# A change to a kernel

A Trainium2 kernel in raw Bass. Each change is traced through the code before it is run; then its result is given, and at the end why.

## The inputs

From the reference program:

~~~python
kernel_name = 'mk_adaln_attn_ffn_d2_seqx_r4_b45e8d'
~~~

The reference program's inputs, by name, type and shape:

~~~text
x: float32 [4, 512, 256]
cond_64: float32 [4, 64]
fside_16xSxS_0: float32 [16, 512, 512]
mask_BxS_bf1: bool [4, 512]
mask_BxS_bk0: bool [4, 512]
L0_cond_g_norm: float32 [256]
L0_cond_Wq: float32 [256, 1024]
L0_cond_Wkv: float32 [256, 128]
L0_cond_q_scale: float32 [64]
L0_cond_k_scale: float32 [64]
L0_cond_null_attn_bias: float32 [16]
L0_cond_w0: float32 [1, 256]
L0_cond_b0: float32 [256]
L0_cond_g0: float32 [256]
L0_cond_w1: float32 [256, 256]
L0_cond_b1: float32 [256]
L0_cond_g1: float32 [256]
L0_cond_w2: float32 [256, 16]
L0_cond_b2: float32 [16]
L0_cond_Wout: float32 [1024, 256]
L0_cond_g_out: float32 [256]
L0_attn_wq: float32 [256, 256]
L0_attn_wk: float32 [256, 256]
L0_attn_wv: float32 [256, 256]
L0_attn_wo: float32 [256, 256]
L0_cond2_wt: float32 [8, 256]
L0_cond2_wg: float32 [8, 64]
L0_cond2_w_gate: float32 [8, 256, 128]
L0_cond2_w_up: float32 [8, 256, 128]
L0_cond2_w_down: float32 [8, 128, 256]
L0_cond2_sw_gate: float32 [256, 256]
L0_cond2_sw_up: float32 [256, 256]
L0_cond2_sw_down: float32 [256, 256]
L0_ffn_w1_w: float32 [1024, 256]
L0_ffn_w1_s: float32 [1024]
L0_ffn_w2_w: float32 [1024, 256]
L0_ffn_w2_s: float32 [1024]
L0_ffn_h1_w: float32 [1024, 1024]
L0_ffn_h1_s: float32 [1024]
L0_ffn_h2_w: float32 [1024, 1024]
L0_ffn_h2_s: float32 [1024]
L0_ffn_w3_w: float32 [256, 1024]
L0_ffn_w3_s: float32 [256]
L1_cond_g_in: float32 [256]
L1_cond_null_attn_bias: float32 [16]
L1_cond_Wq: float32 [256, 1024]
L1_cond_Wkv: float32 [256, 128]
L1_cond_Wo: float32 [1024, 256]
L1_cond_g_out: float32 [256]
L1_attn_wq: float32 [256, 256]
L1_attn_bq: float32 [256]
L1_attn_wk: float32 [256, 256]
L1_attn_bk: float32 [256]
L1_attn_wv: float32 [256, 256]
L1_attn_bv: float32 [256]
L1_attn_wo: float32 [256, 256]
L1_attn_bo: float32 [256]
L1_cond2_wt: float32 [8, 256]
L1_cond2_wg: float32 [8, 64]
L1_cond2_w_gate: float32 [8, 256, 128]
L1_cond2_w_up: float32 [8, 256, 128]
L1_cond2_w_down: float32 [8, 128, 256]
L1_cond2_sw_gate: float32 [256, 256]
L1_cond2_sw_up: float32 [256, 256]
L1_cond2_sw_down: float32 [256, 256]
L1_ffn_attention_mask: float32 [4, 1, 1024, 1024]
L1_ffn_position_ids: int32 [4, 1024]
L1_ffn_router_w: float32 [256, 1]
L1_ffn_router_b: float32 [1]
L1_ffn_wq: float32 [256, 256]
L1_ffn_wk: float32 [256, 256]
L1_ffn_wv: float32 [256, 256]
L1_ffn_wo: float32 [256, 256]
L1_ffn_w1: float32 [256, 1024]
L1_ffn_w2: float32 [1024, 256]
L1_ffn_ln1: float32 [256]
L1_ffn_ln2: float32 [256]
~~~

## The kernel

This version passes the check below. Parts that the changes do not touch are left out, as marked.

~~~python
from contextlib import ExitStack
import numpy as np
import concourse.bass as bass
from concourse import mybir
ALU = mybir.AluOpType
ACT = mybir.ActivationFunctionType
AX = mybir.AxisListType
F32 = mybir.dt.float32
BF16 = mybir.dt.bfloat16
U8 = mybir.dt.uint8
F32R = mybir.dt.float32r
I32 = mybir.dt.int32
U32 = mybir.dt.uint32
P = 128
B = 4
S = 512
NT = S // P
D = 256
DC = D // P
H = 16
DH = 64
INNER = H * DH
MC = INNER // P
# ... lines 24 to 37 left out
        self.engine, self.sem, self.n = engine, sem, 0
# ... lines 39 to 44 left out
        self.banks, self.at = banks, {}
# ... lines 46 to 49 left out
        self.at[item] = (k, turn)
# ... lines 51 to 57 left out
    def emptied(self, item):
        return self.free[self.at[item][0]]
# ... lines 60 to 80 left out
SET = MC // SETS
def quarters(x):
    return x.rearrange("p t (j c) -> p t j c", j=4)
def cond_tiles(nc, ctx, layer):
    sb = lambda n, s, d=F32: ctx.enter_context(nc.sbuf_tensor(f"ca{layer}_" + n, s, d))
    if layer == 0:
        w = {"wq": sb("wq", [P, DC, INNER]), "wkv": sb("wkv", [P, DC, 2 * DH]), "wo": sb("wo", [P, MC, D])}
    else:
        room = {"gate": sb("gate", [P, DC, NX, EW]), "up": sb("up", [P, DC, NX, EW]), "down": sb("down", [P, NX, D])}
        flat = {n: room[n][:, :, :, :].rearrange("p c e m -> p (c e m)") for n in ("gate", "up")}
        down = room["down"][:, :, :].rearrange("p e d -> p (e d)")
        cut = lambda x, lo, n, rows: x[:, lo:lo + n].rearrange("p (r k) -> p r k", r=rows)
        w = {"room": room, "wq": cut(flat["gate"], 0, DC * INNER, DC), "wo": cut(flat["up"], 0, MC * D, MC),
             "wkv": cut(down, 0, DC * 2 * DH, DC),
             "mv": sb("mv", [P, B * NT, 2]), "rstd": sb("rstd", [P, B * NT]), "ve": sb("ve", [P, B * NT]),
             "st": sb("st", [P, NT, 6]),
             "scratch": {"prod": down[:, 256:256 + INNER], "selectors": cut(down, 256 + INNER, MC * P, MC)}}
# ... lines 98 to 104 stand in the diff
    return w
def load_cond(sp, a, w, tmp, sm):
    pre = "L1_cond_"
    def load(dst, src):
        sp.dma_start(dst, src).then_inc(sm["cw_in"], 16)
    load(w["kn"][:, :], a["cond_64"][0:1, :].to_broadcast([P, DH]))
    for half in range(2):
        part = slice(half * DH, half * DH + DH)
        load(w["vn"][part, :], a["cond_64"][1:2, :].rearrange("o d -> d o"))
    load(w["nb"][:, :], a[pre + "null_attn_bias"].unsqueeze(0).to_broadcast([P, H]))
    load(w["g_in"][:, :], a[pre + "g_in"])
    load(w["g_out"][:, :], a[pre + "g_out"])
    load(w["upper"][:, :], a["c_upper"])
    load(tmp["selectors"][:, :, :], a["c_of_head"])
    load(w["wq"][:, :, :], a[pre + "Wq"].rearrange("(c p) n -> p c n", p=P))
    load(w["wkv"][:, :, :], a[pre + "Wkv"].rearrange("(c p) n -> p c n", p=P))
    load(w["wo"][:, :, :], a[pre + "Wo"].rearrange("(c p) n -> p c n", p=P))
def prepare_cond(dve, w, tmp, sm):
# ... lines 123 to 128 stand in the diff
    dve.tensor_copy(w["of_head"][:, :, :], tmp["selectors"][:, :, :])
    link(dve.tensor_scalar(w["kn"][:, :], w["kn"][:, :], DH ** -0.5, None, ALU.mult))
    for c in range(DC):
        link(key_products(dve, w, prod, c))
        link(key_sums(dve, w, prod, c))
def spread_null_value(engine, w):
    for half in range(2):
        part = slice(half * DH, half * DH + DH)
        for s in range(SETS):
            o = 66 * s + half
            ins = engine.tensor_copy(w["vnb"][part, o:o + 61:20], w["vn"][part, :].to_broadcast([DH, SET]))
    return ins
def key_products(engine, w, prod, c):
    return engine.tensor_tensor(prod.rearrange("p (h d) -> p h d", d=DH), w["wq"][:, c, :].rearrange("p (h d) -> p h d", d=DH),
                                w["kn"][:, :].unsqueeze(1).to_broadcast([P, H, DH]), ALU.mult)
def key_sums(dve, w, prod, c):
    for s in range(SETS):
        ins = dve.tensor_reduce(w["wn"][:, c, :].rearrange("p (j c) -> p j c", j=4)[:, :, 2 * s:2 * s + 2],
                                prod[:, 512 * s:512 * s + 512].rearrange("p (j e d) -> p j e d", j=4, d=DH), AX.X, ALU.add)
    return ins
def table_tiles(pr, pt, Q1):
# ... lines 150 to 159 left out
    r.update(w1=take(1, DC, D), w2=take(1, DC, H), tab=take(1, NPOS)[0:H], b2=take(1, 1)[0:H])
    r.update(st=take(1, NP, 6), mv=take(1, NP, 2), ve=take(1, NP), rstd=take(1, NP))
    r.update(xst=take(1, B * NT, 6), xve=take(1, B * NT), square=take(1, DH))
    r.update(prod0=take(2, INNER), prod1=take(2, INNER), selectors=take(2, MC, P))
# ... lines 164 to 167 left out
COND_SEMS = ("ca_chain ca_in ca_toep ca_bias0 ca_bias1 ca_bias2 ca_bias3 ca_bias4 ca_bias5 ca_bias6 ca_bias7 ca_mask ca_B ca_zero ca_var ca_std ca_xn ca_S ca_D ca_X ca_sq "
# ... lines 169 to 171 left out
def cond_attention(nc, env, w, layer, later=None, gated=None):
    L0 = layer == 0
    X, PS, ident, a, hTs = env["X"], env["PS"], env["ident"], env["dram"], env["hTs"]
    U = MC * NT
    N = B * U
    with ExitStack() as ctx:
        sb = lambda n, s, d=F32: ctx.enter_context(nc.sbuf_tensor(f"cb{layer}_" + n, s, d))
        sm = Sems(ctx, nc, COND_SEMS + (TABLE_SEMS if L0 else ""))
        m8, mk = sb("m8", [P, B, S], U8), sb("mk", [P, 2, 10 * P])
        if L0:
            mv, rstd = sb("mv", [P, B * NT, 2]), sb("rstd", [P, B * NT])
        else:
            st, ve, mv, rstd = w["st"], w["ve"], w["mv"], w["rstd"]
        ost, omv, ove, orstd = sb("ost", [P, NT, 6]), sb("omv", [P, NT, 2]), sb("ove", [P, NT]), sb("orstd", [P, NT])
        xn, ob = sb("xn", [P, NT, D]), sb("ob", [P, NT, D])
        QT = (gated["room"] if L0 else sb("QT0", [P, MC, S]), sb("QT1", [P, MC, S]))
        kT = sb("kT", [P, 2, S])
        kv, kd = sb("kv", [P, 2, NT, 2 * DH]), sb("kd", [P, NT, 2, DH])
        sneg, nm, rs = (sb(n, [P, 2, NT, H]) for n in ("sneg", "nm", "rs"))
        pn, rden, cpn = (sb(n, [P, NT, H]) for n in ("pn", "rden", "cpn"))
        rd, rh, rl = sb("rd", [P, NT, P]), sb("rh", [P, S], F32R), sb("rl", [P, S], F32R)
        pr, pt = sb("pr", [P, 2, 2, S]), sb("pt", [P, 2, NT, S])
# ... lines 194 to 200 stand in the diff
                   "key_rows": of_raw(3, 1)[0:NB + 1]}
# ... lines 202 to 208 stand in the diff
        packed = lambda t: P * t * (t + 1) // 2
        xnT = lambda b, c: hTs[:, b * DC + c, :]
        def at(v):
            b, u = divmod(v, U)
            return b, u, u // NT, u % NT
        def first(v):
            return L0 and v < U
        def biases(v, e):
            b, u, m, t = at(v)
            return sc[:, v % 3, e, 0:width(t)] if L0 else bias[:, m % 2, e, packed(t):packed(t) + width(t)]
        def tensor_program(pe):
            def turn_x(b, c):
                bank = ring.put(pe, ("x", b, c))
                pe.wait_ge(sm["ca_xn"], b + 1 if L0 else b)
                for t in range(NT):
                    ins = pe.transpose(PS[:, bank, t * P:t * P + P], xn[:, t, c * P:c * P + P], ident)
# ... lines 225 to 256 left out
            def query_squares(b, s):
                bank = ring.put(pe, ("ss", b, s))
                pe.wait_ge(sm["ca_sq"], MC * b + SET * (s + 1))
# ... lines 260 to 263 left out
            def turn_squares(b):
                bank = ring.put(pe, ("nT", b))
                ring.wait_emptied(pe, ("ss", b, 1))
                for t in range(NT):
                    ins = pe.transpose(PS[:, bank, t * P:t * P + P], nr[:, t * P:t * P + P], ident)
# ... lines 269 to 280 left out
            def turn_null(b):
                bank = ring.put(pe, ("cT", b))
# ... lines 283 to 285 left out
                ins.then_inc(ring.filled(("cT", b)), 1)
            def scores(v):
# ... lines 288 to 293 left out
                for e in range(2):
                    if v >= 2:
                        pe.wait_ge(sm["ca_D"], 2 * (v - 2) + e + 1)
                    part = slice(DH * e, DH * e + DH)
                    ins = pe.matmul(PS[:, 2 * (v % 2) + e, 0:n], QT[b % 2][part, m, t * P:t * P + P],
                                    kT[part, b % 2, 0:n], start=True, stop=True, tile_position=(DH * e, 0))
# ... lines 300 to 308 left out
            def values(b, m):
# ... lines 310 to 314 left out
                for j in range(NT):
                    for e in range(2):
                        part = slice(DH * e, DH * e + DH)
                        ins = pe.matmul(PS[part, bank, j * P:S], kv[:, b % 2, j, DH:2 * DH], pt[:, e, j, j * P:S],
                                        start=(j == 0), stop=(j == NT - 1), tile_position=(0, DH * e))
                ins.then_inc(ring.filled(("O", b, m)), 1)
            def project_out(b, t):
                bank = ring.put(pe, ("out", b, t))
                if t == 0:
                    ring.wait_emptied(pe, ("cT", b))
                for m in range(MC):
# ... lines 326 to 329 left out
                pe.matmul(PS[:, bank, 0:D], cT[:, t * P:t * P + P], w["vw"][:, :], start=False,
# ... lines 331 to 366 left out
            def null_value():
                bank = ring.put(pe, "vw")
                pe.wait_ge(sm["cw_o"], 16 * 2)
                pe.wait_ge(sm["cw_vnb"], 1)
                for m in range(MC):
                    ins = pe.matmul(PS[0:H, bank, 0:D], w["vnb"][:, m * H:m * H + H], w["wo"][:, m, :], start=(m == 0),
                                    stop=(m == MC - 1))
                ins.then_inc(ring.filled("vw"), 1)
# ... lines 375 to 381 left out
            if L0:
# ... lines 383 to 397 left out
                for m in range(SET, MC):
# ... lines 399 to 411 left out
            else:
                banks = [ring.put(pe, ("x", 0, c)) for c in range(DC)]
                for t in range(NT):
                    pe.wait_ge(sm["ca_x0"], t + 1)
                    for c, bank in enumerate(banks):
                        ins = pe.transpose(PS[:, bank, t * P:t * P + P], xn[:, t, c * P:c * P + P], ident)
# ... lines 418 to 423 left out
                for m in range(SET, MC):
# ... lines 425 to 428 left out
            for v in range(N):
# ... lines 430 to 433 left out
                if t == 0 and v:
                    values(*divmod(v // NT - 1, MC))
                turn(v)
                if L0 and v < MC - 2:
                    spread(("bc", 0, v + 2), v + 2, ("rn", 0))
                if L0 and v == MC:
# ... lines 440 to 474 left out
            values(B - 1, MC - 1)
            turn_rows(("rd", B - 1), 2 * B if L0 else B)
            turn_null(B - 1)
            for m in range(MC):
# ... lines 479 to 492 left out
        def vector_program(dve):
            link = Chain(dve, sm["ca_chain"])
            def normalise_x(b):
                for t in range(NT):
                    i = b * NT + t
                    ins = dve.tensor_scalar(xn[:, t, :], X[:, i, :], mv[:, i, 0:1], rstd[:, i:i + 1], ALU.subtract, ALU.mult)
# ... lines 499 to 506 left out
            def keys_values(b):
# ... lines 508 to 512 left out
                k = kv[:, b % 2, :, 0:DH]
                if L0:
                    link(dve.tensor_tensor(k2[:, :, :], k, k, ALU.mult))
                    dve.tensor_reduce(ks[:, :], k2[:, :, :], AX.X, ALU.add).then_inc(sm["ca_ks"], 1)
                else:
                    dve.tensor_scalar(kd[:, :, :, :], k.unsqueeze(2).to_broadcast([P, NT, 2, DH]), DH ** -0.5, None,
                                      ALU.mult).then_inc(sm["ca_kd"], 1)
            def scaled_keys(b):
# ... lines 521 to 523 left out
                link(dve.tensor_tensor(k2[:, :, :], kv[:, b % 2, :, 0:DH], ks[:, :].unsqueeze(2).to_broadcast([P, NT, DH]),
                                       ALU.mult))
                for e in range(2):
                    ins = dve.tensor_tensor(kd[:, :, e, :], k2[:, :, :],
                                            w["qr"][:, 0, :].unsqueeze(1).to_broadcast([P, NT, DH]), ALU.mult)
# ... lines 529 to 532 left out
            def null_scores(b):
# ... lines 534 to 537 left out
                else:
                    dve.scalar_tensor_tensor(out=sneg[:, b % 2], in0=dots, scalar=-1.0,
                                             in1=w["nb"][:, :].unsqueeze(1).to_broadcast([P, NT, H]), op0=ALU.mult,
# ... lines 541 to 545 left out
            def query_squares(b, s):
                bank = ring.take(dve, ("ss", b, s))
                if s == 0:
                    dve.tensor_copy(nr[:, :], PS[:, bank, :]).then_inc(ring.emptied(("ss", b, s)), 1)
                else:
                    ring.wait_emptied(dve, ("ss", b, 0))
                    dve.tensor_tensor(nr[:, :], nr[:, :], PS[:, bank, :], ALU.add).then_inc(ring.emptied(("ss", b, s)), 1)
# ... lines 553 to 556 left out
            def query_norms(b):
# ... lines 558 to 562 left out
                link(dve.tensor_tensor(sneg[:, b % 2], sneg[:, b % 2],
                                       w["nb"][:, :].unsqueeze(1).to_broadcast([P, NT, H]), ALU.add))
# ... lines 565 to 685 left out
            if L0:
# ... lines 687 to 730 left out
                dve.wait_ge(sm["ca_zero"], 1)
# ... lines 732 to 739 left out
                dve.wait_ge(sm["ca_zero"], 2)
                dve.wait_ge(sm["cw_s"], 16 * 5)
                spread_null_value(dve, w).then_inc(sm["cw_vnb"], 1)
            else:
# ... lines 744 to 752 left out
                for m in range(SET, MC):
                    queries(0, m)
                turn_keys(0)
                dve.wait_ge(sm["ca_zero"], 1)
            biased(0)
            biased(1)
            for v in range(N):
# ... lines 760 to 765 left out
                if L0 and v < MC - 2:
# ... lines 767 to 815 left out
            for m in range(MC):
                spread(("rb", B - 1, m), ("O", B - 1, m), B - 1, m)
            for t in range(NT):
                last_stats(t)
                last_normalised(t)
            if later:
                dve.wait_ge(env["loads"]["kw_in"], 12 * 16)
                dve.tensor_tensor(later["bkp"][:, :, :], later["bk"][:, :].unsqueeze(2).to_broadcast([P, CH, 2]),
                                  later["parity"][:, :].unsqueeze(1).to_broadcast([P, CH, 2]), ALU.mult)
                link(dve.tensor_tensor(later["bvh"][:, :], later["bv"][0:H * NT, :], later["head_rows"][:, :], ALU.mult))
            turn_h(B - 1, 0)
            if L0:
                for c in range(DC):
                    block_sums(B - 1, c)
        def pool_program(pool):
# ... lines 831 to 836 stand in the diff
                pool.tensor_scalar(part, m8[:, b, 0:width(t)], 0.0, NEG, ALU.is_equal,
                                   ALU.mult).then_inc(sm["ca_mask"], 1)
                pool.wait_ge(sm["ca_mask"], 2 * (NT * b + t) + 1)
                own = part[:, t * P:t * P + P]
                pool.tensor_tensor(own, own, env["causal"], ALU.add).then_inc(sm["ca_mask"], 1)
            if L0:
                for t in range(2):
                    mask(0, t)
                pool.wait_ge(sm["cw_kn"], 1)
                pool.wait_ge(sm["cw_q"], 16 * 2)
                for c in range(DC):
                    key_products(pool, w, r[f"prod{c}"], c).then_inc(sm["cw_prod"], 1)
                pool.wait_ge(sm["cw_s"], 16 * 5)
                pool.tensor_copy(w["of_head"][:, :, :], r["selectors"]).then_inc(sm["cw_sel"], 1)
                pool.tensor_scalar(w["nb"][:, :], w["nb"][:, :], -1.0, None, ALU.mult).then_inc(sm["cw_sel"], 1)
# ... lines 852 to 856 left out
            for v in range(N):
# ... lines 858 to 866 left out
                else:
                    pool.wait_ge(sm[f"ca_bias{NT * (m % 2) + t}"], 32 * ((MC * b + m) // 2 + 1))
# ... lines 869 to 877 left out
        def scalar_program(act):
            def queries(b, m):
# ... lines 880 to 885 left out
                act.activation(QT[b % 2][:, m, :], PS[:, bank, :], ACT.Copy).then_inc(ring.emptied(("q", b, m)), 1)
# ... lines 887 to 903 left out
                        ring.wait_filled(act, ("p", v - 2, e))
                    act.activation(pr[:, v % 2, e, 0:n], biases(v, e), ACT.Exp, bias=nm[:, b % 2, t, k:k + 1], scale=-1.0,
                                   accum_out=rs[:, b % 2, t, k:k + 1]).then_inc(sm["ca_X"], 1)
            def move(v, e):
                b, u, m, t = at(v)
                bank = ring.take(act, ("p", v, e))
                act.activation(pt[:, e, 0:t + 1, t * P:t * P + P],
                               PS[:, bank, 0:width(t)].rearrange("p (j k) -> p j k", k=P),
                               ACT.Copy).then_inc(ring.emptied(("p", v, e)), 1)
            def values(b, m):
                bank = ring.take(act, ("O", b, m))
                act.activation(QT[b % 2][:, m, :], PS[:, bank, :], ACT.Copy).then_inc(ring.emptied(("O", b, m)), 1)
            def null_exponential(b):
                act.wait_ge(sm["ca_pd"], b + 1)
# ... lines 918 to 924 stand in the diff
            def out_root(b):
                act.wait_ge(sm["ca_ovar"], b + 1)
                act.activation(ove[:, :], ove[:, :], ACT.Sqrt).then_inc(sm["ca_ostd"], 1)
            def turn_x(b, c):
                bank = ring.take(act, ("x", b, c))
                act.activation(xnT(b, c), PS[:, bank, :], ACT.Copy,
                               scale=w["g_in"][:, c:c + 1]).then_inc(ring.emptied(("x", b, c)), 1)
            if not L0:
                turn_x(0, 1)
                act.wait_ge(sm["ca_var"], 1)
                act.activation(ve[:, (B - 1) * NT:], ve[:, (B - 1) * NT:], ACT.Sqrt).then_inc(sm["ca_std"], 1)
            def hidden_root(layer):
                act.wait_ge(sm["rp_var"], layer + 1)
                act.activation(r["ve"], r["ve"], ACT.Sqrt).then_inc(sm["rp_std"], 1)
# ... lines 939 to 943 left out
            def move_hidden(layer):
                act.wait_ge(sm["rp_tr"], layer + 1)
                act.activation(r["hT"][:, 1, :], PS[:, 2:4, :].rearrange("p a b -> p (a b)")[:, 0:NPOS],
                               ACT.Copy).then_inc(sm["rp_ev2"], 1)
            if L0:
# ... lines 949 to 965 left out
                for m in range(SET, MC):
                    queries(0, m)
                    if m == MC - 2:
# ... lines 969 to 976 left out
                act.activation(kv[:, 1, :, :], PS[:, bank, :].rearrange("p (t d) -> p t d", t=NT),
                               ACT.Copy).then_inc(ring.emptied(("kv", 1)), 1)
            exponential(0)
            for v in range(N):
                b, u, m, t = at(v)
                last, more = b > 0, b + 1 < B
                if v + 1 < N:
                    exponential(v + 1)
                if L0 and more and u == 12:
                    key_root(b + 1)
                if L0 and more and u == 24:
                    query_roots(b + 1)
                if t == 0 and v:
                    values(*divmod(v // NT - 1, MC))
                move(v, 0)
                if t < NT - 1:
# ... lines 993 to 999 stand in the diff
                    turn_null(b - 1)
                if last and 10 <= u <= 13:
                    project_out(b - 1, u - 10)
                if L0 and more and 13 <= u <= 16:
                    queries(b + 1, u - 13)
                if L0 and more and 18 <= u <= 21:
                    queries(b + 1, u - 14)
                if last and u == 15:
                    out_root(b - 1)
            null_exponential(B - 1)
            values(B - 1, MC - 1)
            turn_null(B - 1)
            for t in range(NT):
                project_out(B - 1, t)
# ... lines 1014 to 1016 left out
            act.activation(hTs[:, (B - 1) * DC + 1, :], PS[:, bank, :], ACT.Copy,
# ... lines 1018 to 1020 left out
        def sync_program(sp):
# ... lines 1022 to 1028 left out
            if L0:
# ... lines 1030 to 1037 left out
                load("cw_kv", w["kn"][:, :], a["cond_64"][0:1, :].to_broadcast([P, DH]))
                load("cw_kv", w["qr"][:, 0, :], a["L0_cond_q_scale"].unsqueeze(0).to_broadcast([P, DH]))
                load("cw_kv", w["qr"][:, 1, :], a["L0_cond_k_scale"].unsqueeze(0).to_broadcast([P, DH]))
# ... lines 1041 to 1051 left out
                load("cw_s", w["nb"][:, :], a["L0_cond_null_attn_bias"].unsqueeze(0).to_broadcast([P, H]))
                for half in range(2):
                    load("cw_s", w["vn"][half * DH:half * DH + DH, :], a["cond_64"][1:2, :].rearrange("o d -> d o"))
# ... lines 1055 to 1061 left out
                for m in range(MC):
# ... lines 1063 to 1068 left out
            for v in range(N):
# ... lines 1070 to 1075 left out
                if v == 2 * NT - 1:
                    load_chunked(sp, a, later, env["loads"])
# ... lines 1078 to 1089 left out
def gated_tiles(nc, ctx):
    sb = lambda n, s, d=F32: ctx.enter_context(nc.sbuf_tensor("ga_" + n, s, d))
    room = sb("room", [P, MC, S])
# ... lines 1093 to 1127 left out
def gated_attention(nc, env, w):
    X, PS, ident, hTs = env["X"], env["PS"], env["ident"], env["hTs"]
    UNITS = 2 * NT
    LAST = UNITS * GROUPS
    with ExitStack() as ctx:
        sb = lambda n, s, d=F32: ctx.enter_context(nc.sbuf_tensor("gb_" + n, s, d))
        sm = Sems(ctx, nc, GATED_SEMS)
# ... lines 1135 to 1149 left out
        ring = Ring(sm, "r", (4, 5, 7))
# ... lines 1151 to 1528 left out
        def scalar_program(act):
            def key_rows():
                bank = ring.take(act, "rows")
                for k in range(3):
                    ins = act.activation(ks[:, k, :], PS[:, bank, :], ACT.Copy)
                ins.then_inc(ring.emptied("rows"), 1)
            def project(p, name):
# ... lines 1536 to 1538 left out
                act.activation(staged[name], PS[:, bank, :], ACT.Copy, scale=0.25 if name == "wq" else 1.0)\
                   .then_inc(ring.emptied((name, p)), 1)
            def first_pair(name):
                act.activation(staged[name], PS[:, FIRST_PAIR[name], :], ACT.Copy, scale=0.25 if name == "wq" else 1.0)\
                   .then_inc(sm["gt_first"], 1)
            def gate_rows(n):
                bank = ring.take(act, ("gate", n))
                if n == 0:
                    for g in range(HC):
                        part = slice(32 * g, 32 * g + AD)
                        ins = act.activation(qs[part, 0, :], PS[part, bank, :], ACT.Copy, scale=0.25)
                else:
                    ins = act.activation(qs[:, n % 3, :], PS[:, bank, :], ACT.Copy, scale=0.25)
                ins.then_inc(ring.emptied(("gate", n)), 1)
            def project_values(b, k):
# ... lines 1554 to 1557 left out
                act.activation(Vt[:, b % 2, 2 * k:2 * k + 2, :], PS[:, bank, :].rearrange("p (t d) -> p t d", t=2), ACT.Copy)
                for o in range(2):
                    part = slice(64 * o, 64 * o + 64)
                    ins = act.activation(Vb[part, b % 2, 2 * k:2 * k + 2, :, o, :], src[part], ACT.Copy)
# ... lines 1562 to 1574 left out
            def denominators(n):
# ... lines 1576 to 1578 left out
                act.activation(dn[:, :], PS[:, bank, :], ACT.Copy).then_inc(ring.emptied(("den", n)), 1)
            def turn_factors(c):
# ... lines 1581 to 1583 left out
                act.activation(RS[:, :], PS[:, bank, :], ACT.Copy).then_inc(ring.emptied(("R", c)), 1)
# ... lines 1585 to 1711 left out
CR = 32 + NE
# ... lines 1713 to 1715 left out
    sb = lambda n, s, d=F32: ctx.enter_context(nc.sbuf_tensor(f"ex{layer}_" + n, s, d))
# ... lines 1717 to 1743 left out
    sb = lambda n, s, d=F32: ctx.enter_context(nc.sbuf_tensor("ff_" + n, s, d))
# ... lines 1745 to 1769 left out
def expert_layer(nc, env, layer, wr, sel, later=None, out=None):
    L0 = layer == 0
    X, PS, ident, a = env["X"], env["PS"], env["ident"], env["dram"]
    with ExitStack() as ctx:
        sb = lambda n, s, d=F32: ctx.enter_context(nc.sbuf_tensor(f"eb{layer}_" + n, s, d))
        sm = Sems(ctx, nc, EXPERT_SEMS + (FFN_SEMS if L0 else CHOICE_SEMS))
        w = expert_tiles(nc, ctx, layer, later["room"] if L0 else None, env["small"])
# ... lines 1777 to 1780 left out
        comb, cT = sb("comb", [P, NT, CR]), sb("cT", [CR, S], F32R)
        if L0:
# ... lines 1783 to 1785 left out
            tmp = later["scratch"]
# ... lines 1787 to 1815 left out
        mixed, ya, yb = Ring(sm, "m", (7,) if L0 else (7, 3)), Ring(sm, "y", (0,)), Ring(sm, "z", (1,))
        late = None if L0 else Ring(sm, "l", (2, 4, 5, 6))
        at = lambda item: late if item in late.at else mixed
        norm_at = lambda q, k: {(3, 0): 5, (2, 1): 6}.get((q, k), 2 * q + k)
        wide = lambda v: v[:, :].unsqueeze(2).to_broadcast([P, NT, NE])
        with nc.Block() as block:
            def tensor_program(pe):
# ... lines 1823 to 1842 left out
                def turn_weights(b):
                    bank = mixed.put(pe, ("cT", b))
# ... lines 1845 to 1847 left out
                    ins.then_inc(mixed.filled(("cT", b)), 1)
# ... lines 1849 to 1861 left out
                def spread(b, e):
                    bank = spreads.put(pe, ("spread", b, e))
                    if e == 0:
                        mixed.wait_emptied(pe, ("cT", b))
                        if b == 0:
                            pe.wait_ge(sm["ex_rowof"], 1)
                    pe.matmul(PS[:, bank, :], w["row_of"][:, e, :], cT[:, :], start=True,
# ... lines 1869 to 1983 left out
                def null_values():
                    bank = mixed.put(pe, "vw")
                    pe.wait_ge(sm["cw_vnb"], 1)
                    for m in range(MC):
                        ins = pe.matmul(PS[0:H, bank, 0:D], later["vnb"][:, m * H:m * H + H], later["wo"][:, m, :],
                                        start=(m == 0), stop=(m == MC - 1))
                    ins.then_inc(mixed.filled("vw"), 1)
# ... lines 1991 to 2266 left out
            def vector_program(dve):
# ... lines 2268 to 2313 left out
                def copy_weights(b):
                    bank = mixed.take(dve, ("cT", b))
                    dve.tensor_copy(cT[:, :], PS[0:CR, bank, :]).then_inc(sm["ex_rounded"], 1)
                    dve.wait_ge(sm["ex_rounded"], b + 1)
                    dve.tensor_tensor(cT[32:CR, :], PS[32:CR, bank, :], cT[32:CR, :].bitcast(F32),
                                      ALU.subtract).then_inc(mixed.emptied(("cT", b)), 1)
# ... lines 2320 to 2445 left out
                def row_statistics(b):
                    for t in range(NT):
                        ins = dve.bn_stats(later["st"][:, t, :], X[:, b * NT + t, :])
                    stats(ins)
                    for t in range(NT):
                        ins = dve.bn_aggr(later["mv"][:, b * NT + t, :], later["st"][:, t, :])
                    stats(ins)
                    dve.tensor_scalar_add(later["ve"][:, b * NT:b * NT + NT], later["mv"][:, b * NT:b * NT + NT, 1], EPS)\
# ... lines 2454 to 2597 left out
                for b in range(B if L0 else 0):
# ... lines 2599 to 2616 left out
                            route_first(b + 1)
                        elif more and m == 2:
                            route_second(b + 1)
                        elif more and m == 3:
                            route_end(b + 1)
                        elif more and m == 6:
                            copy_weights(b + 1)
                        if b and m == 7:
                            row_statistics(b - 1)
                    first_sums(b, 1, 1)
                    third_sum(b, 1, 1)
                    strassen(b)
                    if not more:
                        prepare_cond(dve, later, tmp, sm)
# ... lines 2631 to 2637 stand in the diff
                    add_out(b, 1)
                for b in range(0 if L0 else B):
                    more, q = b + 1 < B, b - 2
                    for e in range(NX):
                        products(b, e)
                        if e == 0:
                            copy_weights(b)
                        if 1 <= e <= NE:
                            weighted(b, e - 1)
                        if b == 0 and e == 8:
                            angles()
                        if b > 1 and e == 0:
                            turn_normed(q, 0)
                        if b and e == 1:
# ... lines 2652 to 2728 left out
            def scalar_program(act):
                def copy_x(b):
                    bank = mixed.take(act, ("x", b, 0))
                    act.activation(xT[:, b % 2, 0, :], PS[:, bank, :], ACT.Copy).then_inc(mixed.emptied(("x", b, 0)), 1)
# ... lines 2733 to 2735 left out
                def gate_copy(b, e):
# ... lines 2737 to 2739 left out
                    act.activation(gs[:, e % 2, :], PS[:, bank, :], ACT.Copy).then_inc(gates.emptied(("gate", b, e)), 1)
                def copy_y(b):
                    bank = yb.take(act, ("down", b))
                    act.activation(yT[:, 1, :], PS[:, bank, :], ACT.Copy).then_inc(yb.emptied(("down", b)), 1)
# ... lines 2744 to 2756 left out
                def strassen(b, step):
                    for x in range(2):
# ... lines 2759 to 2764 left out
                        act.activation(sa[:, n % 2, :], PS[:, bank, :], ACT.Copy).then_inc(gates.emptied(("P1", n)), 1)
# ... lines 2766 to 2773 left out
                def copy_rows(b, half):
                    bank = mixed.take(act, ("rows", b, half))
                    act.activation(Y[:, b * NT + 2 * half:b * NT + 2 * half + 2, 0:D],
                                   PS[:, bank, :].rearrange("p (t d) -> p t d", d=D),
                                   ACT.Copy).then_inc(mixed.emptied(("rows", b, half)), 1)
                def mask_columns(b):
                    bank = mixed.take(act, ("A", b))
                    act.activation(A[:, :, :], PS[:, bank, 0:NT * R].rearrange("p (t r) -> p t r", t=NT),
                                   ACT.Copy).then_inc(mixed.emptied(("A", b)), 1)
                def turn_choice(b):
                    bank = mixed.take(act, ("ST", b))
                    act.activation(ST[:, b, :], PS[0:R, bank, :], ACT.Copy).then_inc(mixed.emptied(("ST", b)), 1)
                def chosen_mask(b):
                    bank = mixed.take(act, ("ms", b))
                    act.activation(ms[:, b, :], PS[0:R, bank, 0:R], ACT.Copy).then_inc(mixed.emptied(("ms", b)), 1)
# ... lines 2789 to 2796 left out
                def token_values(q):
                    item = ("v", q)
                    bank = at(item).take(act, item)
                    act.activation(V[:, :, 0:AD], PS[0:R, bank, 0:D].rearrange("p (h d) -> p h d", d=AD),
                                   ACT.Copy).then_inc(at(item).emptied(item), 1)
                def turn_queries(q):
                    item = ("qkT", q)
                    bank = at(item).take(act, item)
                    act.activation(qkT[:, :, :, :].rearrange("p k c r -> p (k c r)"), PS[:, bank, 0:2 * HC * R],
                                   ACT.Copy).then_inc(at(item).emptied(item), 1)
# ... lines 2807 to 2809 left out
                def turn_probabilities(q):
                    for half in range(2):
                        item = ("pT", q, half)
                        bank = at(item).take(act, item)
                        act.activation(pT[:, 8 * half:8 * half + 8, :].rearrange("p h r -> p (h r)"), PS[0:R, bank, 0:8 * R],
                                       ACT.Copy).then_inc(at(item).emptied(item), 1)
                def turn_mixed(q):
                    item = ("oT", q)
                    bank = at(item).take(act, item)
                    act.activation(oT[:, :], PS[:, bank, 0:DC * R], ACT.Copy).then_inc(at(item).emptied(item), 1)
# ... lines 2820 to 2840 left out
                if L0:
                    act.wait_ge(sm["cs_var"], B - 1)
                    done = later["ve"][:, 0:(B - 1) * NT]
# ... lines 2844 to 2936 left out
            def sync_program(sp):
                load_experts(sp, a, w, sm, layer)
                if L0:
# ... lines 2940 to 2942 left out
                    load_cond(sp, a, later, tmp, sm)
# ... lines 2944 to 2964 left out
def chunked_tiles(nc, ctx):
    sb = lambda n, s, d=F32: ctx.enter_context(nc.sbuf_tensor("cc_" + n, s, d))
    w = {"wq": sb("wq", [P, DC, D]), "wk": sb("wk", [P, DC, D]), "wv": sb("wv", [P, DC, D]),
         "wo": sb("wo", [P, DC, D]), "bq": sb("bq", [P, CH]), "bk": sb("bk", [P, CH]), "bv": sb("bv", [P, D]),
         "bo": sb("bo", [P, D]), "parity": sb("parity", [P, 2]), "group": sb("group", [P, HR]),
         "head_rows": sb("head_rows", [H * NT, D]), "later": sb("later", [P, NT, NT]),
         "bkp": sb("bkp", [P, CH, 2]), "bvh": sb("bvh", [H * NT, D])}
    return w
def load_chunked(sp, a, w, sm):
    for n in ("wq", "wk", "wv", "wo"):
        sp.dma_start(w[n][:, :, :], a["L1_attn_" + n].rearrange("(c p) n -> p c n", p=P)).then_inc(sm["kw_in"], 16)
    for n in ("bv", "bo"):
        sp.dma_start(w[n][:, :], a["L1_attn_" + n].unsqueeze(0).to_broadcast([P, D])).then_inc(sm["kw_in"], 16)
    for n in ("bq", "bk"):
        sp.dma_start(w[n][:, :], a["L1_attn_" + n]).then_inc(sm["kw_in"], 16)
    for n in ("parity", "group", "head_rows"):
# ... lines 2981 to 2987 stand in the diff
    VW = 32
    with ExitStack() as ctx:
        sb = lambda n, s, d=F32: ctx.enter_context(nc.sbuf_tensor("cd_" + n, s, d))
        sm = Sems(ctx, nc, CHUNKED_SEMS)
        q, k = sb("q", [P, 2, CH, S]), sb("k", [P, 2, CH, 2, S])
        V = sb("V", [P, 2, NT, H, VW])
        hm, hr = sb("hm", [P, B, DC, NT]), sb("hr", [P, B, DC, H, NT])
# ... lines 2995 to 3001 stand in the diff
        rden, O, OT = sb("rden", [P, H]), sb("O", [P, 2, NT, D]), sb("OT", [P, DC, S])
        turned = Ring(sm, "cc_t", (4, 5))
        mixed = Ring(sm, "cc_m", (6, 7))
        bt = lambda s: divmod(s, NT)
        with nc.Block() as block:
            @block.tensor
            def _(pe):
                def project(name, b, ch):
                    bank = mixed.put(pe, (name, b, ch))
                    for c in range(DC):
                        ins = pe.matmul(PS[:, bank, :], w["w" + name][:, c, ch * P:ch * P + P], hTs[:, b * DC + c, :],
                                        start=(c == 0), stop=(c == DC - 1))
                    ins.then_inc(mixed.filled((name, b, ch)), 1)
                def project_values(b, half):
# ... lines 3016 to 3030 left out
                def mean_values(b):
                    bank = mixed.put(pe, ("vm", b))
# ... lines 3033 to 3037 left out
                    ins.then_inc(mixed.filled(("vm", b)), 1)
# ... lines 3039 to 3049 left out
                def turn_chunk_weights(b):
                    bank = mixed.put(pe, ("aiT", b))
# ... lines 3052 to 3054 left out
                    ins.then_inc(mixed.filled(("aiT", b)), 1)
# ... lines 3056 to 3082 left out
                            pe.wait_ge(sm["cc_ones"], 2)
                    for i in range(HC):
                        turned.wait_emptied(pe, ("p", s, i))
                        for g in range(HC):
                            ins = pe.matmul(PS[32 * g:32 * g + 32, bank, i * P:i * P + P], V[:, b % 2, t, HC * i + g, :],
                                            pt[:, i, g * P:g * P + P], start=True, stop=True, tile_position=(0, 32 * g))
                    ins.then_inc(turned.filled(("A", s)), 1)
                def finish(s):
                    b, t = bt(s)
                    bank = mixed.put(pe, ("R", s))
                    turned.wait_emptied(pe, ("A", s))
                    for i in range(HC):
                        ins = pe.transpose(PS[:, bank, i * P:i * P + P], A[:, s % 2, i * P:i * P + P], ident)
                    ins.then_inc(mixed.filled(("R", s)), 1)
                    bank = mixed.put(pe, ("I", s))
                    mixed.wait_emptied(pe, ("aiT", b))
                    pe.wait_ge(sm["cc_vm"], b + 1)
                    pe.matmul(PS[:, bank, 0:D], aiT[:, b % 2, t * P:t * P + P], vm[:, b % 2, :], start=True,
                              stop=True).then_inc(mixed.filled(("I", s)), 1)
                def turn_out(b, c):
                    bank = mixed.put(pe, ("OT", b, c))
                    mixed.wait_emptied(pe, ("I", b * NT + NT - 1))
                    for t in range(NT):
                        ins = pe.transpose(PS[:, bank, t * P:t * P + P], O[:, b % 2, t, c * P:c * P + P], ident)
                    ins.then_inc(mixed.filled(("OT", b, c)), 1)
                def project_out(b, half):
                    bank = mixed.put(pe, ("out", b, half))
                    mixed.wait_emptied(pe, ("OT", b, 0))
                    mixed.wait_emptied(pe, ("OT", b, 1))
                    for e in range(2):
                        t = 2 * half + e
                        for c in range(DC):
                            ins = pe.matmul(PS[:, bank, e * D:e * D + D], OT[:, c, t * P:t * P + P], w["wo"][:, c, :],
                                            start=(c == 0), stop=(c == DC - 1))
# ... lines 3117 to 3169 left out
            def _(dve):
# ... lines 3171 to 3196 left out
                def chunk_scores(b):
                    bank = mixed.take(dve, ("si", b))
                    dve.tensor_tensor(si[:, :, :, :], PS[:, bank, 0:NT * H * NT].rearrange("p (t h j) -> p t h j", t=NT, j=NT),
                                      w["later"][:, :, :].unsqueeze(2).to_broadcast([P, NT, H, NT]),
                                      ALU.add).then_inc(mixed.emptied(("si", b)), 1)
                    mixed.wait_emptied(dve, ("si", b))
                    link(dve.tensor_reduce(mi[:, :, :], si[:, :, :, :], AX.X, ALU.max))
                    dve.tensor_tensor(si[:, :, :, :], si[:, :, :, :], mi[:, :, :].unsqueeze(3).to_broadcast([P, NT, H, NT]),
                                      ALU.subtract).then_inc(sm["cc_isub"], 1)
                def chunk_weights(b):
                    dve.wait_ge(sm["cc_iexp"], b + 1)
                    link(dve.tensor_reduce(ri[:, :, :], si[:, :, :, :], AX.X, ALU.add))
                    link(dve.reciprocal(ri[:, :, :], ri[:, :, :]))
                    if b:
                        mixed.wait_emptied(dve, ("aiT", b - 1))
                    dve.tensor_tensor(ai[:, :, :, :], si[:, :, :, :], ri[:, :, :].unsqueeze(3).to_broadcast([P, NT, H, NT]),
# ... lines 3213 to 3222 stand in the diff
                    if s >= 2:
                        dve.wait_ge(sm["cc_exp"], s - 1)
                    dve.tensor_tensor(sc[:, s % 2].rearrange("p g (i k) -> p (g i) k", k=P), s4,
                                      mx[:, :].unsqueeze(2).to_broadcast([P, H, P]), ALU.subtract).then_inc(sm["cc_sub"], 1)
                def finish(s):
                    b, t = bt(s)
                    bank = mixed.take(dve, ("R", s))
                    inside = PS[:, bank, :].rearrange("p (h d) -> p h d", d=VW)
                    ot = O[:, b % 2, t, :].rearrange("p (h d) -> p h d", d=AD)
                    link(dve.reciprocal(rden[:, :], inside[:, :, AD]))
                    dve.tensor_tensor(ot, inside[:, :, 0:AD], rden[:, :].unsqueeze(2).to_broadcast([P, H, AD]),
                                      ALU.mult).then_inc(mixed.emptied(("R", s)), 1)
                    mixed.wait_emptied(dve, ("R", s))
                    bank = mixed.take(dve, ("I", s))
# ... lines 3237 to 3279 left out
                            chunk_scores(b + 1)
                    elif t == 3 and more:
                        project_values(b + 1, 0)
                        project_values(b + 1, 1)
                        chunk_weights(b + 1)
                finish(N - 1)
                turn_out(B - 1, 0)
                turn_out(B - 1, 1)
                project_out(B - 1, 0)
                project_out(B - 1, 1)
            @block.gpsimd
            def _(pool):
                for n in range(2):
                    pool.memset(V[:, n], 0.0).then_inc(sm["cc_zero"], 1)
# ... lines 3294 to 3299 stand in the diff
                                 .to_broadcast([P, B * DC, H, NT])).then_inc(sm["cc_hr"], 1)
                for b in range(B):
                    xv = X[:, b * NT:b * NT + NT, :]
                    pool.tensor_tensor(xv, xv, w["bo"][:, :].unsqueeze(1).to_broadcast([P, NT, D]),
                                       ALU.add).then_inc(sm["cc_xbo"], 1)
            @block.scalar
            def _(act):
                def keys(b, ch):
                    bank = mixed.take(act, ("k", b, ch))
                    for e in range(2):
                        ins = act.activation(k[:, b % 2, ch, e, :], PS[:, bank, :], ACT.Identity,
                                             bias=w["bkp"][:, ch, e:e + 1], scale=w["parity"][:, e:e + 1])
                    ins.then_inc(mixed.emptied(("k", b, ch)), 1)
                def chunk_exponential(b):
# ... lines 3314 to 3317 left out
                    act.activation(pr[:, s % 2], sc[:, s % 2], ACT.Exp).then_inc(sm["cc_exp"], 1)
                def turn(s, i):
                    bank = turned.take(act, ("p", s, i))
                    act.activation(pt[:, i, :], PS[:, bank, :], ACT.Copy).then_inc(turned.emptied(("p", s, i)), 1)
                def values(s):
                    bank = turned.take(act, ("A", s))
                    act.activation(A[:, s % 2, :], PS[:, bank, :], ACT.Copy).then_inc(turned.emptied(("A", s)), 1)
                keys(0, 0)
                keys(0, 1)
                exponential(0)
                chunk_exponential(0)
                for s in range(N):
                    b, t = bt(s)
                    more = b + 1 < B
                    turn(s, 0)
# ... lines 3333 to 3339 stand in the diff
                    turn(s, 2)
                    turn(s, 3)
                    values(s)
                    if s + 1 < N:
                        exponential(s + 1)
                    if t == 2 and more:
                        chunk_exponential(b + 1)
        nc.all_engine_barrier(sems_to_clear=sm.all)
def routed_weights(nc, env, ctx):
    sb = lambda n, s, d=F32: ctx.enter_context(nc.sbuf_tensor("rw_" + n, s, d))
    w = {n: sb(n, [P, DC, D]) for n in ("wq", "wk", "wv", "wo")}
    w.update(w1=sb("w1", [P, DC, DF]), w2=sb("w2", [P, FC, D]), ln1=sb("ln1", [P, DC]), ln2=sb("ln2", [P, DC]),
             router=sb("router", [P, DC]), router_b=sb("router_b", [P, 1]), ones=sb("ones", [P, S]),
             before=sb("before", [P, NT, S]), ranks=sb("ranks", [P, KSEL]), inv=sb("inv", [P, HD]),
# ... lines 3354 to 3357 left out
    sm = w["loaded"]
# ... lines 3359 to 3378 left out
        sb = lambda n, s, d=F32: ctx.enter_context(nc.sbuf_tensor(n, s, d))
        env = {"dram": a, "loads": Sems(ctx, nc, "rw_in kw_in gw_in ex_small")}
        env["PS"] = ctx.enter_context(nc.psum_tensor("PS", [P, 8, 512], F32))
# ... lines 3382 to 3384 left out
        env.update(ident=cI[:, :], head_of=sb("head_of", [P, SETS, 32]), causal=cCm[:, :])
# ... lines 3386 to 3409 left out
def shape_constants():
# ... lines 3411 to 3413 left out
    half, col, s, m = p // DH, np.arange(32), np.arange(SETS), np.arange(MC)
# ... lines 3415 to 3426 left out
    at, ag, an = p // 32, p // NB % HC, p % NB
# ... lines 3428 to 3441 left out
    later = np.arange(NT)[None, :] > np.arange(NT)[:, None]
    c["c_later"] = np.broadcast_to(np.where(later, NEG, 0.0), (P, NT, NT)).astype(np.float32)
# ... lines 3444 to 3490 left out
~~~

## The check

Each version is built for the chip and then run in the instruction-level simulator with its race detector on. The run must end, and the outputs must be finite and agree with the reference within bounds. A version can fail by a data race, a semaphore race, a deadlock, NaN or inf, wrong values, a read of memory that it has not written, or a refusal by the build. The simulator fills memory that was never written with NaN and refuses most reads of bytes that still belong to an earlier tile. The race detector takes semaphore waits and drains, with what follows from them, as order. Queue order serves between TensorE's matmuls and transposes, except in the row-tile case below; on another engine it does not order a compute instruction's write after an earlier compute instruction's read, whatever the distance. It also counts as data races, when nothing orders them, two engines on one PSUM bank and 32-partition quadrant, reads included; two matmuls from different row tiles of one tiling mode into one bank and quadrant; and two Pool instructions in which different Q7 cores both read or both write the same 16 partitions, the cores being counted from each operand's start partition. A wait on an engine's compute instruction covers its earlier compute instructions. Most reads of SBUF or PSUM bytes last written under another tensor's name are refused, padding included.

## Change 1, to the kernel above

~~~diff
--- before.py
+++ after.py
@@ -98,7 +98,7 @@
     w.update({
         "g_in": sb("g_in", [P, DC]), "g_out": sb("g_out", [P, DC]),
         "kn": sb("kn", [P, DH]), "wn": sb("wn", [P, DC, H]), "vn": sb("vn", [P, 1]),
-        "vnb": sb("vnb", [P, MC * H]), "vw": sb("vw", [H, D]), "nb": sb("nb", [P, H]),
+        "vnb": sb("vnb", [P, MC * H]), "vw": sb("vw", [P, D]), "nb": sb("nb", [P, H]),
         "sc": sb("sc", [P, 4]), "qr": sb("qr", [P, 2, DH]),
         "of_head": sb("of_head", [P, MC, P], F32R), "upper": sb("upper", [P, 1]),
     })
@@ -123,6 +123,7 @@
     prod = tmp["prod"]
     link = Chain(dve, sm["cw_chain"])
     dve.wait_ge(sm["cw_in"], 16 * 11)
+    dve.memset(w["vw"][:, :], 0.0)
     link(dve.memset(w["vnb"][:, :], 0.0))
     link(dve.tensor_scalar(w["nb"][:, :], w["nb"][:, :], -1.0, None, ALU.mult))
     spread_null_value(dve, w).then_inc(sm["cw_vnb"], 1)
@@ -194,7 +195,7 @@
         if L0:
             sc = sb("sc", [P, 3, 2, S])
             toep, sq, nr = sb("toep", [P, H, S]), sb("sq", [P, SET, S]), sb("nr", [P, S])
-            cT, k2 = nr[0:H, :], xn[:, :, 0:DH]
+            cT, k2 = nr, xn[:, :, 0:DH]
             ks, rn = sb("ks", [P, NT]), sb("rn", [P, NT, H])
             of_raw = lambda lo, n: mk[:, 0, lo * P:(lo + n) * P]
             raw = {"of_block": of_raw(0, 1), "own_rows": of_raw(1, 2).rearrange("p (e k) -> p e k", e=2),
@@ -202,7 +203,7 @@
             r = table_tiles(pr, pt, QT[1])
         else:
             bias = sb("bias", [P, 2, 2, 10 * P])
-            cT = sb("cT", [H, S])
+            cT = sb("cT", [P, S])
         ring = Ring(sm, "r", (4, 5, 6, 7))
         place = lambda h: 4 * (h // 2 % SET) + 2 * (h // 2 // SET) + h % 2
         width = lambda t: P * (t + 1)
@@ -831,6 +832,9 @@
             pool.memset(rd[:, :, :], 0.0).then_inc(sm["ca_zero"], 1)
             if L0:
                 pool.memset(w["vnb"][:, :], 0.0).then_inc(sm["ca_zero"], 1)
+                pool.memset(w["vw"][:, :], 0.0).then_inc(sm["ca_zero"], 1)
+            else:
+                pool.memset(cT[:, :], 0.0).then_inc(sm["ca_zero"], 1)
             pool.wait_ge(sm["ca_in"], 16 * (B + 1 if L0 else B))
             def mask(b, t):
                 part = mk[:, b % 2, packed(t):packed(t) + width(t)]
@@ -918,7 +922,9 @@
                 act.activation(pn[:, :, :], pn[:, :, :], ACT.Exp).then_inc(sm["ca_pn"], 1)
             def turn_null(b):
                 bank = ring.take(act, ("cT", b))
-                act.activation(cT[:, :], PS[0:H, bank, :], ACT.Copy).then_inc(ring.emptied(("cT", b)), 1)
+                if not L0 and b == 0:
+                    act.wait_ge(sm["ca_zero"], 2)
+                act.activation(cT[0:H, :], PS[0:H, bank, :], ACT.Copy).then_inc(ring.emptied(("cT", b)), 1)
             def project_out(b, t):
                 bank = ring.take(act, ("out", b, t))
                 act.activation(ob[:, t, :], PS[:, bank, 0:D], ACT.Copy).then_inc(ring.emptied(("out", b, t)), 1)
@@ -993,7 +999,8 @@
                     move(v, 1)
                 if L0 and v == MC:
                     bank = ring.take(act, "vw")
-                    act.activation(w["vw"][:, :], PS[0:H, bank, 0:D], ACT.Copy).then_inc(ring.emptied("vw"), 1)
+                    act.wait_ge(sm["ca_zero"], 3)
+                    act.activation(w["vw"][0:H, :], PS[0:H, bank, 0:D], ACT.Copy).then_inc(ring.emptied("vw"), 1)
                 if last and u == 0:
                     null_exponential(b - 1)
                 if last and u == 4:
@@ -2631,7 +2638,7 @@
                     add_out(b, 0)
                     if not more:
                         bank = mixed.take(dve, "vw")
-                        dve.tensor_copy(later["vw"][:, :], PS[0:H, bank, 0:D]).then_inc(mixed.emptied("vw"), 1)
+                        dve.tensor_copy(later["vw"][0:H, :], PS[0:H, bank, 0:D]).then_inc(mixed.emptied("vw"), 1)
                         dve.wait_ge(sm["cs_std"], 1)
                         done = slice(0, (B - 1) * NT)
                         stats(dve.reciprocal(later["rstd"][:, done], later["ve"][:, done]))
@@ -2981,7 +2988,7 @@
         sp.dma_start(w[n][:, :], a["c_" + n]).then_inc(sm["kw_in"], 16)
     sp.dma_start(w["later"][:, :, :], a["c_later"]).then_inc(sm["kw_in"], 16)
 CHUNKED_SEMS = ("cc_chain cc_S cc_sub cc_exp cc_zero cc_ones cc_hm cc_hr cc_kb cc_xbo cc_isub cc_iexp cc_ai cc_vm "
-                "cc_t_full0 cc_t_full1 cc_t_free0 cc_t_free1 cc_m_full0 cc_m_full1 cc_m_free0 cc_m_free1")
+                "cc_rest cc_t_full0 cc_t_full1 cc_t_free0 cc_t_free1 cc_m_full0 cc_m_full1 cc_m_free0 cc_m_free1")
 def chunked_attention(nc, env, w):
     X, PS, ident, hTs = env["X"], env["PS"], env["ident"], env["hTs"]
     N = B * NT
@@ -2995,7 +3002,7 @@
         kmb, kb = sb("kmb", [P, CH, B, NT]), sb("kb", [P, CH * B, HR, NT])
         si, ai = sb("si", [P, NT, H, NT]), sb("ai", [P, NT, H, NT])
         mi, ri = sb("mi", [P, NT, H]), sb("ri", [P, NT, H])
-        aiT, vm = sb("aiT", [H * NT, 2, S]), sb("vm", [H * NT, 2, D])
+        aiT, vm = sb("aiT", [P, 2, S]), sb("vm", [P, 2, D])
         mx = sb("mx", [P, H])
         sc, pr, pt = sb("sc", [P, 2, HC, 4 * P]), sb("pr", [P, 2, HC, 4 * P]), sb("pt", [P, 4, S])
         A = sb("A", [P, 2, S])
@@ -3213,10 +3220,12 @@
                                       ALU.mult).then_inc(sm["cc_ai"], 1)
                 def mean_values(b):
                     bank = mixed.take(dve, ("vm", b))
-                    dve.tensor_tensor(vm[:, b % 2, :], PS[0:H * NT, bank, 0:D], w["head_rows"][:, :],
+                    if b == 0:
+                        dve.wait_ge(sm["cc_rest"], 2)
+                    dve.tensor_tensor(vm[0:H * NT, b % 2, :], PS[0:H * NT, bank, 0:D], w["head_rows"][:, :],
                                       ALU.mult).then_inc(mixed.emptied(("vm", b)), 1)
                     mixed.wait_emptied(dve, ("vm", b))
-                    dve.tensor_tensor(vm[:, b % 2, :], vm[:, b % 2, :], w["bvh"][:, :], ALU.add).then_inc(sm["cc_vm"], 1)
+                    dve.tensor_tensor(vm[0:H * NT, b % 2, :], vm[0:H * NT, b % 2, :], w["bvh"][:, :], ALU.add).then_inc(sm["cc_vm"], 1)
                 def shifted(s):
                     dve.wait_ge(sm["cc_S"], s + 1)
                     link(dve.tensor_reduce(mx[:, :], s4, AX.X, ALU.max))
@@ -3294,6 +3303,8 @@
                 for n in range(2):
                     pool.wait_ge(sm["cc_zero"], n + 1)
                     pool.memset(V[:, n, :, :, AD], 1.0).then_inc(sm["cc_ones"], 1)
+                pool.memset(aiT[:, :, :], 0.0).then_inc(sm["cc_rest"], 1)
+                pool.memset(vm[:, :, :], 0.0).then_inc(sm["cc_rest"], 1)
                 pool.wait_ge(sm["cc_hm"], 1)
                 pool.tensor_copy(hr[:, :, :, :, :].rearrange("p b c h j -> p (b c) h j"),
                                  hm[:, :, :, :].rearrange("p b c j -> p (b c) j").unsqueeze(2)
@@ -3333,7 +3344,9 @@
                     turn(s, 1)
                     if t == 0:
                         bank = mixed.take(act, ("aiT", b))
-                        act.activation(aiT[:, b % 2, :], PS[0:H * NT, bank, :], ACT.Copy)\
+                        if b == 0:
+                            act.wait_ge(sm["cc_rest"], 1)
+                        act.activation(aiT[0:H * NT, b % 2, :], PS[0:H * NT, bank, :], ACT.Copy)\
                            .then_inc(mixed.emptied(("aiT", b)), 1)
                     elif more and t < 3:
                         keys(b + 1, t - 1)
~~~

### Trace

1. The diff, hunk by hunk.
- `vw` in `cond_tiles`: [H, D] becomes [P, D], so 16 rows become 128, for both layers.
- `prepare_cond` (layer 1 tiles): an unlinked DVE memset of `vw` before the linked `vnb` memset.
- L0 `cT`: `nr[0:H, :]` becomes `nr`.
- L1 `cT`: [H, S] becomes [P, S].
- `pool_program`: an extra memset, of `vw` in L0 (`ca_zero` 3) or of `cT` in L1 (`ca_zero` 2).
- Scalar `turn_null`: writes `cT[0:H, :]`, and L1 waits for `ca_zero` 2 at b = 0.
- Scalar `vw` copy in L0: waits for `ca_zero` 3 and writes rows 0:H.
- `expert_layer` DVE copy: writes `later["vw"][0:H, :]`.
- `CHUNKED_SEMS`: adds `cc_rest`.
- `aiT`, `vm`: [64, ...] become [P, ...].
- Chunked DVE `mean_values`: waits for `cc_rest` 2 at b = 0 and writes rows 0:64.
- Chunked Pool: memsets of `aiT` and `vm`.
- Chunked scalar `aiT` copy: waits for `cc_rest` 1 at b = 0 and writes rows 0:64.

2. Space. Each widened tensor has the same bytes per partition as before: `vw` 1024, L1 `cT` 2048, `aiT` 4096, `vm` 2048. The allocator already reserved those bytes on all 128 partitions for the shorter shapes. Growth is zero.

3. Shapes of the unchanged matmuls. `pe.matmul(PS[:, bank, 0:D], cT[:, t * P:t * P + P], w["vw"][:, :], start=False,` now has K = 128 on both operands: `cT` is 128 rows in both layers, and `vw` is 128 rows. The output is still 128 x 256 in one bank. In `finish`, `aiT[:, b % 2, ...]` and `vm[:, b % 2, :]` both have 128 rows. The operands start at partition 0, so each matmul now spans all row groups. The Trainium skill's PSUM page warns of two matmuls from different row tiles in one bank; a full-height matmul in the bank of the full-height `wo` products introduces no second partial row tile.

4. L0 values: what do rows 16 to 127 of `nr` hold when `project_out` reads them? `query_squares` writes `nr[:, :]` from `PS[:, bank, :]`, and adds a second bank over all 128 rows. `turn_squares` then transposes `nr[:, t * P:t * P + P]` in full against `ident`. A NaN row in `nr` would spoil the products in `project_out`, since NaN times 0 is NaN. The rows are sums of squares, hence finite, and they meet `vw` rows 16 to 127, which must be zero. The contribution is then 0.

5. L0 zeros in `vw`. Pool issues `memset(rd)` (1), `memset(vnb)` (2), `memset(vw)` (3), none of them behind the `ca_in` wait. The scalar engine does `act.wait_ge(sm["ca_zero"], 3)` before its copy into rows 0:16, so the overlapping write is ordered. PE reads `vw` only after the "vw" bank was emptied by that scalar copy; its wait line falls among the omitted lines 326 to 329 or elsewhere, but rows 0:16 already needed it. Order from Pool to scalar to PE carries rows 16 to 127 as well.

6. Do the older `ca_zero` waits get ambiguous? DVE waits for 1 and 2 in L0. The third increment comes from the same Pool engine after the first two, and the check takes an engine's compute instruction as covering its earlier compute ones. At 1 only `rd` can have been counted, at 2 `rd` and `vnb`. In L1 DVE waits for 1 and `rd` is still first. Lines 852 to 856 are omitted; any increment in them comes after these memsets in Pool's order.

7. L0 ordering on `nr`. The PE read now covers rows 16 to 127 too. Does a new race with DVE arise? Take b = 1, u = 10: `project_out(0, 0)` reads `nr`. The squares that fill it for batch 1 come from queries moved at u = 13 to 21 of batch 0, and `turn_squares(1)` on PE waits with `ring.wait_emptied(pe, ("ss", b, 1))`. That orders the DVE write before all later PE reads. The next DVE write, for batch 2, takes its data after u = 13 of batch 1 and writes all 128 rows in one instruction. It had to be ordered after the old read of rows 0:16 by the same matmul, and the same wait covers the added rows. The last batch has no following squares. `turn_null` writes only rows 0:16, as before.

8. L1 `cT`. Pool memsets all 128 rows (`ca_zero` 2), the scalar engine waits for 2 before its first rows 0:16 write, and PE waits with `ring.wait_emptied(pe, ("cT", b))` at t = 0. For b = 1 to 3 the scalar wait is already behind it and only rows 0:16 are rewritten. Rows 16 to 127 stay zero under the name `cT`. Pool touches SBUF here, which is legal. No wait precedes the Pool memset that depends on the scalar engine, so no cycle forms.

9. L1 `vw`. In `prepare_cond`, `dve.memset(w["vw"][:, :], 0.0)` has no link. Can the later `tensor_copy(later["vw"][0:H, :], ...)` race it, since the VectorE page says that a DVE DRAIN is not a fence? The very next instruction is `link(dve.memset(w["vnb"]...))`, whose chain wait covers the earlier memset; the `tensor_copy` follows `prepare_cond` in the same DVE program. L1 cond attention reads `vw` in a later block. Its rows 16 to 127 are zero and `cT` rows 16 to 127 are zero. The Chain body is among the omitted lines, but `wn` and `prod` in the same function already rely on its waiting.

10. Alias check on `vw` in L1: `sb("vw", [P, D])` is a tensor of its own, not cut from `room`, so the memset overwrites no expert weight still in use. In L0 it is likewise its own tensor.

11. Chunked `aiT`. Pool: two `V` memsets, two `cc_zero` waits on its own memsets, the ones, then `aiT` (`cc_rest` 1) and `vm` (`cc_rest` 2), all ahead of `pool.wait_ge(sm["cc_hm"], 1)`. The scalar engine at s = 0 waits for 1, which is the `aiT` memset, covering both slots. At b = 1, slot 1 is written after the same wait. PE's `finish` does `mixed.wait_emptied(pe, ("aiT", b))`, so rows 64 to 127 are ordered too.

12. Chunked `vm`. DVE at b = 0 waits for 2, then writes `vm[0:H * NT, 0, :]` from `PS[0:64]` with `head_rows` [64, D]; the add takes `bvh` [64, D]. The shapes agree at 64 x 256. One PSUM input per DVE instruction remains. PE waits with `cc_vm >= b + 1`, behind both. At b = 3 slot 1 is reused: rows 0:64 have the guards they had, and rows 64 to 127 are never written again.

13. Can the new DVE or scalar waits stall? `cc_rest` depends only on Pool memsets and `cc_zero`, never on DVE, ACT or PE. No deadlock. The Pool memsets all start at partition 0, so no Q7 core overlap arises. `cc_rest` is in `CHUNKED_SEMS`, and the closing barrier clears `sm.all`.

14. Weighing. Every widened read has a writer for its added rows: `nr` by DVE, the others by memset. Each memset is waited for before the overlapping partial write. The riskiest new access is the PE read of `nr` rows 16 to 127 in L0, which carries leftover squares; it is closed by the full-row `dve.tensor_copy(nr[:, :], PS[:, bank, :])` and the zeroed `vw` rows guarded by `ca_zero` 3. The forecast is a pass, with small doubt from the omitted lines around the `nr` reuse.

Verdict before the run: it passes the check (chance of passing: 90 in 100).

### Result

The version passed the check. It also gave the right result on a Trainium2 chip.

## Why change 1 passed

A near version failed with a data race:

~~~text
RaceCondition: Serialization hazard (Pool instruction with Q7 core 4 writing SBUF partitions 64-79 then Pool instruction with Q7 core 0 writing SBUF partitions 64-79): the earlier instruction is Pool instruction #946 and engine Pool is only synchronized with Pool instructions through #944 when the current instruction issues; two Q7 cores both reading, or both writing, the same 16 SBUF partitions at the same time can corrupt data and hang the Pool engine (seen on trn2 hardware). Make the Pool engine wait for the earlier instruction's completion before it issues the current one.
Earlier instruction:
[cut]
~~~

From that version to this one:

~~~diff
--- before.py
+++ after.py
@@ -3105,6 +3105,4 @@
                     mixed.wait_emptied(pe, ("aiT", b))
                     pe.wait_ge(sm["cc_vm"], b + 1)
-                    if s == 0:
-                        pe.wait_ge(sm["cc_rest"], 1)
                     pe.matmul(PS[:, bank, 0:D], aiT[:, b % 2, t * P:t * P + P], vm[:, b % 2, :], start=True,
                               stop=True).then_inc(mixed.filled(("I", s)), 1)
@@ -3223,4 +3221,6 @@
                 def mean_values(b):
                     bank = mixed.take(dve, ("vm", b))
+                    if b == 0:
+                        dve.wait_ge(sm["cc_rest"], 2)
                     dve.tensor_tensor(vm[0:H * NT, b % 2, :], PS[0:H * NT, bank, 0:D], w["head_rows"][:, :],
                                       ALU.mult).then_inc(mixed.emptied(("vm", b)), 1)
@@ -3304,6 +3304,6 @@
                     pool.wait_ge(sm["cc_zero"], n + 1)
                     pool.memset(V[:, n, :, :, AD], 1.0).then_inc(sm["cc_ones"], 1)
-                pool.memset(aiT[H * NT:P, :, :], 0.0)
-                pool.memset(vm[H * NT:P, :, :], 0.0).then_inc(sm["cc_rest"], 1)
+                pool.memset(aiT[:, :, :], 0.0).then_inc(sm["cc_rest"], 1)
+                pool.memset(vm[:, :, :], 0.0).then_inc(sm["cc_rest"], 1)
                 pool.wait_ge(sm["cc_hm"], 1)
                 pool.tensor_copy(hr[:, :, :, :, :].rearrange("p b c h j -> p (b c) h j"),
@@ -3345,4 +3345,6 @@
                     if t == 0:
                         bank = mixed.take(act, ("aiT", b))
+                        if b == 0:
+                            act.wait_ge(sm["cc_rest"], 1)
                         act.activation(aiT[0:H * NT, b % 2, :], PS[0:H * NT, bank, :], ACT.Copy)\
                            .then_inc(mixed.emptied(("aiT", b)), 1)
~~~

The place most easily broken is the Pool zeroing of `aiT` and `vm` in the chunked block. The near version cleared only the upper rows, `pool.memset(aiT[H * NT:P, :, :], 0.0)`, so its operand starts at partition 64. The check counts the Q7 cores of a Pool instruction from each operand's start partition, so core 0 writes partitions 64-79 there, as the message reports. Neighbouring Pool memsets start at partition 0, where core 4 writes 64-79. No wait separated them; the message reports Pool synchronized only through #944 while #946 was still open. The pair is not named; likely it is the `V[:, n, :, :, AD]` memset followed by the `aiT` one.

This version writes `pool.memset(aiT[:, :, :], 0.0)` and `pool.memset(vm[:, :, :], 0.0)`. Both start at partition 0, so each core keeps its own 16 partitions from one Pool instruction to the next.

Full-height memsets now also cover rows 0 to 63, which the scalar engine and DVE write. The added `act.wait_ge(sm["cc_rest"], 1)` and `dve.wait_ge(sm["cc_rest"], 2)` order those writes after the zeros. PE gets the order through the ring wait `mixed.wait_emptied(pe, ("aiT", b))` and the semaphore wait on `cc_vm`. The deciding rule is stated in the check, and the message shows it applied.

The trace in hindsight. The forecast was right. Step 13 decided the real risk: "all start at partition 0", though "so no Q7 core overlap arises" was stated without the rule of the start partition; steps 11 and 12 closed the ordering of the partial writes. Step 14 ranked the PE read of `nr` as riskiest, not the Pool starts. Step 7 is loose: the wait it quotes orders the DVE write before later PE reads, and does not itself order the next DVE write after an old read; some of the lines that do are left out. Step 5 rested on omitted lines for the PE wait on "vw", step 6 for later `ca_zero` increments, step 9 for the Chain body. The pass settles these for the simulator and its race detector.

To carry over. When Pool memsets are added to clear the unused rows of a widened tensor, compare the start partition of each with its Pool neighbours: a start at 64 beside a full-height memset with a start at 0 puts two Q7 cores on the same partitions unless Pool has a wait or an explicit drain in between.
